# Graph network layers with edge gathers, windowed segment sums and normalisation

A Trainium2 kernel in raw Bass, and a series of changes to it. Each change is traced through the code, then its result is given.

The kernel runs five edge passes over 106250 edges, each preceded by work that stores a node table in DRAM. Each round of a pass handles 208 groups of 512 edges through four slots: Pool gathers table rows into `gat`, the vector engine builds one-hot matrices in `hot`, the tensor engine sums each group into PSUM bank 4 or 5, and `accumulate` adds a 64-column window into `acc`. In pass 0 the tensor engine also multiplies edge features, the vector engine adds them to the gathered rows, and ACT applies Relu into `hid`. Node stages walk ten chunks of 640 nodes with two alternating buffers. Semaphore counts order the engines against one another, and several are primed at the start so that the first slots or banks count as free.

## The inputs

The reference program's inputs, by name, type and shape:

~~~text
x: float32 [6250, 128]
src: int32 [106250]
dst: int32 [106250]
edge_attr_128: float32 [106250, 128]
edge_type_4: int32 [106250]
edge_weight: float32 [106250]
L0_gnn_u: float32 [64, 128]
L0_gnn_W1a: float32 [256, 256]
L0_gnn_b1a: float32 [256]
L0_gnn_W1b: float32 [256, 128]
L0_gnn_b1b: float32 [128]
L0_gnn_W2a: float32 [384, 256]
L0_gnn_b2a: float32 [256]
L0_gnn_W2b: float32 [256, 128]
L0_gnn_b2b: float32 [128]
L1_gnn_W: float32 [128, 128]
L1_gnn_b: float32 [128]
L1_gnn_Wr: float32 [128, 128]
L1_gnn_br: float32 [128]
L1_gnn_gamma: float32 [128]
L1_gnn_beta: float32 [128]
L2_gnn_W: float32 [128, 128]
L2_gnn_b: float32 [128]
L3_gnn_W1: float32 [4, 128, 128]
L3_gnn_root1: float32 [128, 128]
L3_gnn_b1: float32 [128]
L3_gnn_W2: float32 [4, 128, 128]
L3_gnn_root2: float32 [128, 128]
L3_gnn_b2: float32 [128]
~~~

## The kernel

This version passes the check below. Parts that the changes do not touch are left out, as marked.

~~~python
from contextlib import ExitStack
import numpy as np
import concourse.bass as bass
from concourse import mybir
P = 128
N = 6250
E = 106250
F = 128
HID = 256
RELS = 4
U = 4
SLOTS = 4
GE = U * P
ITERS = -(-E // (GE * SLOTS))
GROUPS = ITERS * SLOTS
TILES = GROUPS * U
EP = TILES * P
WIN = 64
WINDOWS = -(-N // WIN)
CT = 5
CH = CT * P
CHUNKS = -(-N // (2 * CH)) * 2
NP = CHUNKS * CH
NT = NP // P
SUB = CH // 2
ACC = NP + WIN
PRIME_SLOT = SLOTS
PRIME_BANK = 2
PRIME_PAIR = 4
EPS = 1e-5
# ... lines 31 to 34 left out
ALU = mybir.AluOpType
ACT = mybir.ActivationFunctionType
AX_X = mybir.AxisListType.X
def gnn(nc, x_rows, x_cols, src, dst, first, etype, eweight, ea_cols, u0, W1a, b1a, W1b, b1b, W2a, b2a, W2b, b2b,
        gW, gb, gWr, gbr, gamma, beta, mW, mb, rW1, rroot1, rb1, rW2, rroot2, rb2, out):
    with ExitStack() as ctx:
        def sb(name, shape, dt=F32):
            return ctx.enter_context(nc.sbuf_tensor(name, shape, dt))
        def sem(name):
            return ctx.enter_context(nc.semaphore(name))
        def sems(name, n):
            return [sem(f"{name}{i}") for i in range(n)]
        tables = [nc.dram_tensor("table_pre", [NP, HID], F32).ap(),
                  nc.dram_tensor("table_gcn", [NP, F], F32).ap(),
                  nc.dram_tensor("table_mean", [NP, F], F32).ap(),
                  nc.dram_tensor("table_rel1", [NP * RELS, F], F32).ap(),
                  nc.dram_tensor("table_rel2", [NP * RELS, F], F32).ap()]
        acc = sb("acc", [P, 3, ACC])
        rest = acc[:, 1, 0:NP]
        X = sb("X", [P, NT, F])
# ... lines 55 to 57 left out
        local = sb("local", [P, TILES])
        src_lo = sb("src_lo", [P, TILES])
        src_hi = sb("src_hi", [P, TILES])
        ew = sb("ew", [P, TILES])
        firstf = sb("firstf", [P, GROUPS])
        base = sb("base", [P, GROUPS])
        basei = sb("basei", [1, GROUPS], I32)
        slot_idx = sb("slot_idx", [P, SLOTS, U], I32)
        ident = sb("ident", [P, P])
        iota = sb("iota", [P, P])
        iota_b = sb("iota_b", [P, P], BF16)
        ones_b = sb("ones_b", [P, P], BF16)
        zeros_b = sb("zeros_b", [P, P], BF16)
# ... lines 71 to 85 left out
        MINL, MAXL, SLOW, FAST, STEP, WOFF, EPSC, NMEAN, SSQ, VAR, RSTD, SCALE, SHIFT, WMIN, WMAX, WNEG, RNDS, STDB, WMAXP, WNEGP = range(20)
# ... lines 87 to 94 left out
        work = sb("work", [P, 12800])
        def view(at, *shape):
            size = int(np.prod(shape))
            names = "abc"[:len(shape)]
# ... lines 99 to 124 left out
        bank = [ctx.enter_context(nc.psum_tensor(f"bank{i}", [P, 512], F32)) for i in range(8)]
        HIST = 6
# ... lines 127 to 136 left out
        STORED = 16 * CHUNKS // 2
# ... lines 138 to 140 left out
        def chunks(eng, body):
            body(0, 0, False)
            body(1, 1, False)
            with eng.Fori(1, CHUNKS // 2 - 1) as it:
                body(it * 2, 0, False)
                body(it * 2 + 1, 1, False)
            body(CHUNKS - 2, 0, False)
            body(CHUNKS - 1, 1, True)
        def later(k, n):
            return not isinstance(k, int) or k >= n
        def cols(k, sub=None):
            return bass.ds(k * CH, CH) if sub is None else bass.ds(k * CH + sub * SUB, SUB)
        def node_rows(table, k):
            return table.rearrange("(t p) c -> p t c", p=P)[:, bass.ds(k * CT, CT), :]
        xT0_ready = sems("xT0_ready", 2)
        y_done, y_added = sem("y_done"), sem("y_added")
        def start_sp(sp):
            sp.dma_start(w1a[:, :, :], W1a.rearrange("(c p) n -> p c n", p=P)).then_inc(s_weight, 16)
            sp.dma_start(b1a_row[:, :], b1a.partition_broadcast(P)).then_inc(s_weight, 16)
            def load(k, s, last):
                if later(k, 2):
                    sp.wait_ge(y_done, k - 1)
                sp.sem_inc(gate, 1)
                sp.dma_start(xT0[:, s, :], x_cols[:, cols(k)]).then_inc(xT0_ready[s], 16)
            chunks(sp, load)
        def start_act_loads(act):
            act.dma_start(staging_a, dst).then_inc(s_idx, 16)
            act.dma_start(staging_c, first.partition_broadcast(P)).then_inc(s_idx, 16)
            act.dma_start(srci[:, :], src).then_inc(s_idx, 16)
            act.dma_start(staging_b, etype).then_inc(s_idx, 16)
# ... lines 171 to 173 left out
            act.dma_start(bias[:, B2A0:B2A0 + 1], b2a[0:F].rearrange("(f o) -> f o", o=1)).then_inc(s_param, 16)
            act.dma_start(bias[:, B2A1:B2A1 + 1], b2a[F:HID].rearrange("(f o) -> f o", o=1)).then_inc(s_param, 16)
            act.dma_start(bias[:, U0:U0 + 1], u0.rearrange("(f o) -> f o", o=1)).then_inc(s_param, 16)
            act.dma_start(b2b_row[:, :], b2b.partition_broadcast(P)).then_inc(s_param, 16)
# ... lines 178 to 187 left out
        PARAMS = 16 * 23
        def start_pe(pe):
            pe.wait_ge(s_weight, 32)
            def body(k, s, last):
                pe.wait_ge(xT0_ready[s], (k - s) * 8 + 16)
                if later(k, 1):
                    pe.wait_ge(y_added, k * 3)
                for t in range(CT):
                    mm = pe.matmul(bank[t // 2][:, t % 2 * HID:(t % 2 + 1) * HID], xT0[:, s, t * P:(t + 1) * P],
                                   w1a[:, 0, :], start=True, stop=True)
                mm.then_inc(y_done, 1)
            chunks(pe, body)
        def start_dve_rows(dve):
            dve.wait_ge(s_weight, 32)
            def body(k, s, last):
                for b in range(3):
                    n = 2 if b < 2 else 1
                    dve.wait_ge(y_done, k + 1)
                    if later(k, 2):
                        dve.wait_ge(table_stored[0][s], (k - s) * 8)
                    dve.tensor_tensor(pre_rows[:, s, 2 * b:2 * b + n, :],
                                      bank[b][:, 0:n * HID].rearrange("p (t h) -> p t h", t=n),
                                      b1a_row[:, :].unsqueeze(1).broadcast_to([P, n, HID]), ALU.add).then_inc(y_added, 1)
            chunks(dve, body)
        def start_act_store(act):
            def body(k, s, last):
                act.wait_ge(y_added, k * 3 + 3)
                act.dma_start(node_rows(tables[0], k), pre_rows[:, s, :, :]).then_inc(table_stored[0][s], 16)
            chunks(act, body)
        def start_pool(pool):
            pool.iota(staging_d[:, 0:P], pattern=[[1, P]], base=0, channel_multiplier=0).then_inc(s_const, 1)
            pool.memset(ident[:, :], 0.0).then_inc(s_const, 1)
            pool.memset(ones_b[:, :], 1.0).then_inc(s_const, 1)
            pool.memset(zeros_b[:, :], 0.0).then_inc(s_const, 1)
            pool.memset(acc[:, :, :], 0.0).then_inc(s_const, 1)
            pool.memset(stat[:, EPSC:EPSC + 1], EPS).then_inc(s_const, 1)
            pool.wait_ge(s_const, 2)
            pool.affine_select(out=ident[:, :], in_=ident[:, :], compare_op=ALU.not_equal, fill=1.0, base=0,
                               pattern=[[-1, P]], channel_multiplier=1).then_inc(s_ident, 1)
            pool.wait_ge(s_vote, 3)
            RMAX = bass.bass_isa.ReduceOp.max
            pool.partition_all_reduce(stat[:, SLOW:SLOW + 1], stat[:, MAXL:MAXL + 1], P, RMAX).then_inc(s_all, 1)
            pool.partition_all_reduce(stat[:, WMAX:WMAX + 1], stat[:, WMAXP:WMAXP + 1], P, RMAX).then_inc(s_all, 1)
            pool.partition_all_reduce(stat[:, WNEG:WNEG + 1], stat[:, WNEGP:WNEGP + 1], P, RMAX).then_inc(s_all, 1)
        def start_dve(dve):
            n = [0]
            def done(ins):
                n[0] += 1
                ins.then_inc(s_prep, 1)
                dve.wait_ge(s_prep, n[0])
            dve.wait_ge(s_const, 6)
            done(dve.tensor_copy(iota[:, :], staging_d[:, 0:P]))
            done(dve.tensor_copy(iota_b[:, :], staging_d[:, 0:P]))
            dve.wait_ge(s_idx, 80)
            done(dve.tensor_copy(dstf[:, :], staging_a))
            done(dve.tensor_copy(firstf[:, :], staging_c))
            done(dve.tensor_tensor(local[:, :].rearrange("p (g u) -> p g u", u=U),
# ... lines 245 to 271 left out
        def load_rounds(eng):
            eng.wait_ge(s_rounds, 1)
            return eng.value_load(roundsi[0:1, 0:1], min_val=1, max_val=WINDOWS)
        def groups(eng, rounds, body, each_round=None):
            with eng.Fori(0, rounds) as r:
                if each_round:
                    each_round(r)
                with eng.Fori(0, ITERS) as it:
                    m = r * ITERS + it
                    body(it, m, m * SLOTS)
        def idx_of(p):
            return reli if p >= 3 else srci
        def pass_act_first(act, p, rounds):
            if p:
                act.wait_ge(idx_ready[p - 1], rounds * GROUPS + SLOTS)
                act.sem_inc(gate, 1)
            if p in (1, 2, 4):
                act.sem_inc(idx_ready[p], SLOTS)
                return
            for q in range(SLOTS):
                act.copy(slot_idx[:, q, :], idx_of(p)[:, q * U:(q + 1) * U]).then_inc(idx_ready[p], 1)
        def next_idx(act, p, it, m, q):
            act.wait_ge(gathered[p][q], (m + 1) * 16 * U)
            act.sem_inc(gate, 1)
            act.copy(slot_idx[:, q, :], idx_of(p)[:, bass.ds((it * SLOTS + SLOTS + q) * U, U)]).then_inc(idx_ready[p], 1)
        def pass_pool(pool, p, rounds):
            width = HID if p == 0 else F
# ... lines 299 to 301 left out
            def body(it, m, n):
                for q in range(SLOTS):
                    pool.wait_ge(idx_ready[p], n + q + 1)
                    pool.sem_inc(gate, 1)
                    if p == 0:
                        pool.wait_ge(relu_done, (n + q) * 2 + 2)
                    else:
                        pool.wait_ge(seg_done[p], n + q + 1)
                    pool.sem_inc(gate, 1)
                    for u in range(U):
                        pool.indirect_dma_start(
                            gat[:, q, u, 0:width], None, tables[p],
                            bass.IndirectOffsetOnAxis(ap=slot_idx[:, q, u:u + 1].bitcast(U32), axis=0),
                        ).then_inc(gathered[p][q], 16)
            groups(pool, rounds, body)
        def round_setup(dve, p, r):
            s = setup_step[p]
            dve.wait_ge(s, r * 4 + 1)
            dve.tensor_scalar(base[:, :], firstf[:, :], stat[:, FAST:FAST + 1], stat[:, WOFF:WOFF + 1],
                              ALU.mult, ALU.add).then_inc(s, 1)
            dve.wait_ge(s, r * 4 + 2)
            dve.tensor_tensor(local[:, :].rearrange("p (g u) -> p g u", u=U),
                              dstf[:, :].rearrange("p (g u) -> p g u", u=U),
                              base[:, :].unsqueeze(2).broadcast_to([P, GROUPS, U]), ALU.subtract).then_inc(s, 1)
            dve.tensor_copy(basei[:, :], base[0:1, :]).then_inc(s, 1)
            dve.wait_ge(s, r * 4 + 4)
            dve.tensor_tensor(stat[:, WOFF:WOFF + 1], stat[:, WOFF:WOFF + 1], stat[:, STEP:STEP + 1],
                              ALU.add).then_inc(s, 1)
        def load_bases(dve, it):
            return [dve.value_load(basei[0:1, bass.ds(it * SLOTS + q, 1)], min_val=0, max_val=NP) for q in range(SLOTS)]
        def one_hot(dve, p, it, n, q):
            dve.wait_ge(seg_done[p], n + q + 1)
            mine = local[:, bass.ds((it * SLOTS + q) * U, U)]
            ins = dve.tensor_tensor(hot[:, q, :].rearrange("p (u w) -> p u w", u=U),
                                    iota[:, 0:WIN].unsqueeze(1).broadcast_to([P, U, WIN]),
                                    mine.unsqueeze(2).broadcast_to([P, U, WIN]), ALU.is_equal)
            if p == 0:
# ... lines 339 to 341 left out
                for u in range(U):
                    ins = dve.tensor_scalar(hot_lo[:, q, u, :], iota_b[:, :],
                                            src_lo[:, bass.ds((it * SLOTS + q) * U + u, 1)], None, ALU.is_equal)
            ins.then_inc(hot_ready[p], 1)
        def weighted_hot(dve, p, it, n, q):
            dve.wait_ge(seg_done[p], n + q + 1)
            for u in range(U):
                t = (it * SLOTS + q) * U + u
                ins = dve.tensor_scalar(hot[:, q, u * WIN:(u + 1) * WIN], iota[:, 0:WIN], local[:, bass.ds(t, 1)],
                                        ew[:, bass.ds(t, 1)], ALU.is_equal, ALU.mult)
            ins.then_inc(hot_ready[p], 1)
        def accumulate(dve, p, at, n, q):
            planes = 3 if p == 0 else 1
            there = acc[:, 0:planes, bass.ds(at, WIN)]
            dve.wait_ge(seg_done[p], n + q + 1 + PRIME_SLOT)
            dve.wait_ge(accumulated[p], n + q + PRIME_BANK)
            dve.tensor_tensor(there, there, bank[4 + q % 2][:, 0:planes * WIN].rearrange("p (c w) -> p c w", c=planes),
                              ALU.add).then_inc(accumulated[p], 1)
        def pass_dve(dve, p, rounds):
            dve.sem_inc(accumulated[p], PRIME_BANK)
            dve.memset(stat[:, WOFF:WOFF + 1], 0.0).then_inc(setup_step[p], 1)
            if p == 0:
                dve.sem_inc(pre_added, PRIME_PAIR)
            else:
                dve.wait_ge(acc_zero[p], 1)
            def body(it, m, n):
                at = load_bases(dve, it)
                if p == 0:
                    for q in range(SLOTS):
                        one_hot(dve, p, it, n, q)
                        for h in range(2):
                            g = gat[:, q, 2 * h:2 * h + 2, :].rearrange("p u c -> p (u c)")
                            dve.wait_ge(gathered[p][q], (m + 1) * 16 * U)
                            dve.wait_ge(pre_done, (n + q) * 2 + h + 1 + 2 * SLOTS)
                            dve.tensor_tensor(g, g, bank[q % 2 * 2 + h][:, :], ALU.add).then_inc(pre_added, 1)
                        if q:
                            accumulate(dve, p, at[q - 1], n, q - 1)
                    accumulate(dve, p, at[SLOTS - 1], n, SLOTS - 1)
                else:
                    for q in range(SLOTS):
                        (weighted_hot if p >= 3 else one_hot)(dve, p, it, n, q)
                    for q in range(SLOTS):
                        accumulate(dve, p, at[q], n, q)
            def setup(r):
                round_setup(dve, p, r)
                dve.wait_ge(setup_step[p], r * 4 + 5)
                dve.sem_inc(gate, 1)
            with dve.Fori(0, rounds) as r:
                setup(r)
                with dve.Fori(0, ITERS) as it:
                    m = r * ITERS + it
                    body(it, m, m * SLOTS)
                if p == 0:
                    dve.wait_ge(hot_ready[0], (r + 1) * GROUPS)
                    dve.tensor_scalar(src_lo[:, :], src_lo[:, :], 0.0, -1.0, ALU.mult, ALU.add)
            dve.wait_ge(accumulated[p], rounds * GROUPS + PRIME_BANK)
            dve.sem_inc(pass_done[p], 1)
        def segment_sum(pe, p, n, q):
            pe.wait_ge(hot_ready[p], n + q + 1)
            pe.wait_ge(accumulated[p], n + q + 1)
            into = bank[4 + q % 2]
            if p:
                for u in range(U):
                    mm = pe.matmul(into[:, 0:WIN], gat[:, q, u, 0:F], hot[:, q, u * WIN:(u + 1) * WIN],
                                   start=(u == 0), stop=(u == U - 1))
            else:
                for c in range(2):
                    for u in range(U):
                        pe.matmul(into[:, c * WIN:(c + 1) * WIN], hid[:, q, u * HID + c * F:u * HID + (c + 1) * F],
                                  hot[:, q, u * WIN:(u + 1) * WIN], start=(u == 0), stop=(u == U - 1))
                upper = hot[:, q, :].bitcast(BF16).rearrange("p (u w t) -> p u w t", u=U, t=2)
                for u in range(U):
                    pe.matmul(into[:, 2 * WIN:3 * WIN], ones_b[:, :], upper[:, u, :, 1], start=(u == 0), stop=(u == U - 1))
                for u in range(U):
                    mm = pe.matmul(bank[HIST][:, 0:NT], hot_lo[:, q, u, :], hot_hi[:, q, u, :], start=False, stop=False,
                                   skip_group_check=True)
            mm.then_inc(seg_done[p], 1)
        def pass_pe(pe, p, rounds):
            pe.sem_inc(seg_done[p], PRIME_SLOT)
            if p == 0:
                pe.sem_inc(pre_done, 2 * SLOTS)
                pe.wait_ge(s_const, 6)
                pe.matmul(bank[HIST][:, 0:NT], zeros_b[:, :], zeros_b[:, 0:NT], start=True, stop=False, skip_group_check=True)
            def pre(m, n, q):
                pe.wait_ge(ea_ready[q], (m + 1) * 16)
                for h in range(2):
                    pe.wait_ge(pre_added, (n + q) * 2 + h + 1)
                    for j in range(2):
                        u = 2 * h + j
                        mm = pe.matmul(bank[q % 2 * 2 + h][:, j * HID:(j + 1) * HID], ea[:, q, u * P:(u + 1) * P],
                                       w1a[:, 1, :], start=True, stop=True)
                    mm.then_inc(pre_done, 1)
            def body(it, m, n):
                if p == 0:
                    for q in range(SLOTS):
                        pre(m, n, q)
                        if q:
                            pe.wait_ge(relu_done, (n + q - 1) * 2 + 2 + 2 * SLOTS)
                            segment_sum(pe, p, n, q - 1)
                    pe.wait_ge(relu_done, (n + SLOTS - 1) * 2 + 2 + 2 * SLOTS)
                    segment_sum(pe, p, n, SLOTS - 1)
                else:
                    for q in range(SLOTS):
                        pe.wait_ge(gathered[p][q], (m + 1) * 16 * U)
                        segment_sum(pe, p, n, q)
            groups(pe, rounds, body)
        def pass0_act(act, rounds):
            act.sem_inc(relu_done, 2 * SLOTS)
            pass_act_first(act, 0, rounds)
            act.preload_act_table(ACT.Relu)
            def body(it, m, n):
                for q in range(SLOTS):
                    for h in range(2):
                        act.wait_ge(pre_added, (n + q) * 2 + h + 1 + PRIME_PAIR)
                        act.wait_ge(seg_done[0], n + q + 1)
                        act.activation(hid[:, q, h * 2 * HID:(h + 1) * 2 * HID],
                                       gat[:, q, 2 * h:2 * h + 2, :].rearrange("p u c -> p (u c)"),
                                       ACT.Relu).then_inc(relu_done, 1)
                    next_idx(act, 0, it, m, q)
            groups(act, rounds, body)
        def pass_act(act, p, rounds):
            def body(it, m, n):
                for q in range(SLOTS):
                    next_idx(act, p, it, m, q)
            groups(act, rounds, body)
        def pass0_sp(sp, rounds):
            def body(it, m, n):
                for q in range(SLOTS):
                    sp.wait_ge(pre_done, (n + q) * 2 + 2)
                    sp.sem_inc(gate, 1)
                    sp.dma_start(ea[:, q, :], ea_cols[:, bass.ds((it * SLOTS + q) * GE, GE)]).then_inc(ea_ready[q], 16)
            groups(sp, rounds, body)
        def norm_stats(dve, step, k, s):
            for j in range(CT):
                ins = dve.bn_stats(bn[:, s, j, :], tsum[:, s, j, :])
            ins.then_inc(step, 1)
            dve.wait_ge(step, k * 4 + 1)
            dve.sem_inc(gate, 1)
            for j in range(CT):
                ins = dve.bn_aggr(mv[:, s * CT + j, :], bn[:, s, j, :])
            ins.then_inc(step, 1)
        def norm_root(act, step, root, k, s):
            act.wait_ge(step, k * 4 + 2)
            act.activation(std[:, s * CT:(s + 1) * CT], mv[:, s * CT:(s + 1) * CT, 1], ACT.Sqrt,
                           bias=stat[:, EPSC:EPSC + 1]).then_inc(root, 1)
        def norm_apply(dve, step, root, k, s, to):
            dve.wait_ge(root, k + 1)
            dve.reciprocal(rstd[:, s * CT:(s + 1) * CT], std[:, s * CT:(s + 1) * CT]).then_inc(step, 1)
            dve.wait_ge(step, k * 4 + 3)
            for j in range(CT):
                ins = dve.tensor_scalar(to(j), tsum[:, s, j, :], mv[:, s * CT + j, 0:1], rstd[:, s * CT + j:s * CT + j + 1],
                                        ALU.subtract, ALU.mult)
            ins.then_inc(step, 1)
        def x_row(k):
            return lambda j: X[:, bass.ds(k * CT + j, 1), :].rearrange("p o f -> p (o f)")
# ... lines 497 to 505 left out
        def add_x(dve, k, s, a, b, done):
            for t0, n, b_ in two_banks(a, b):
                dve.tensor_tensor(tsum[:, s, t0:t0 + n, :], b_.rearrange("p (t f) -> p t f", f=F),
                                  X[:, bass.ds(k * CT + t0, n), :], ALU.add).then_inc(done, 1)
        def clear_sums(pool, p, read):
            pool.wait_ge(read, CHUNKS)
            pool.sem_inc(gate, 1)
            pool.memset(acc[:, 0, :], 0.0).then_inc(acc_zero[p + 1], 1)
# ... lines 514 to 517 left out
        def node0_sp(sp):
            sp.wait_ge(pass_done[0], 1)
            def load(k, s, last):
                if later(k, 2):
                    sp.wait_ge(n0_hid, k - 1)
                sp.sem_inc(gate, 1)
                sp.dma_start(xT[:, s, :], x_cols[:, cols(k)]).then_inc(n0_xT[s], 16)
            chunks(sp, load)
        def node0_pool(pool):
            def store(k, s, last):
                if last:
                    clear_sums(pool, 0, n0_mean)
                pool.wait_ge(n0_rows, k + 1)
                pool.sem_inc(gate, 1)
                pool.dma_start(node_rows(tables[1], k), rows[:, s, :, :]).then_inc(table_stored[1][s], 16)
            chunks(pool, store)
        def node0_pe(pe):
            pe.wait_ge(s_param, PARAMS)
# ... lines 536 to 540 left out
            def agg(k, s):
                pe.wait_ge(n0_mean, k + 1)
                if later(k, 1):
                    pe.wait_ge(n0_aggT, k * 2)
# ... lines 545 to 549 left out
            def body(k, s, last):
                pe.wait_ge(n0_xT[s], (k - s) * 8 + 16)
                if later(k, 1):
                    pe.wait_ge(n0_relu, k * 4)
                for c in range(2):
                    for sub in range(2):
                        pe.matmul(bank[2 + 2 * c + sub][:, 0:SUB], w2a[:, 0, c * F:(c + 1) * F],
                                  xT[:, s, sub * SUB:(sub + 1) * SUB], start=True, stop=False)
                pe.wait_ge(n0_aggT, k * 2 + 2)
                for c in range(2):
                    for sub in range(2):
                        mm = pe.matmul(bank[2 + 2 * c + sub][:, 0:SUB], w2a[:, 1, c * F:(c + 1) * F],
                                       aggT[:, s, sub * SUB:(sub + 1) * SUB], start=False, stop=True)
                mm.then_inc(n0_hid, 1)
                if not last:
                    agg(k + 1, 1 - s)
                pe.wait_ge(n0_relu, k * 4 + 4)
                if later(k, 1):
                    pe.wait_ge(n0_sum, k * 2)
                else:
                    pe.wait_ge(n0_deg, 1)
                for t0, n, into in two_banks(6, 7):
                    for j in range(n):
                        for c in range(2):
                            at = c * CH + (t0 + j) * P
                            mm = pe.matmul(into[:, j * F:(j + 1) * F], h2T[:, s, at:at + P], w2b[:, c, :],
                                           start=(c == 0), stop=(c == 1))
                mm.then_inc(n0_out, 1)
            agg(0, 0)
            chunks(pe, body)
        def node0_act(act):
# ... lines 581 to 584 left out
            def body(k, s, last):
                act.wait_ge(n0_hid, k + 1)
                for c in range(2):
                    for sub in range(2):
                        act.activation(h2T[:, s, c * CH + sub * SUB:c * CH + (sub + 1) * SUB],
                                       bank[2 + 2 * c + sub][:, 0:SUB], ACT.Relu, bias=c2[:, c:c + 1]).then_inc(n0_relu, 1)
                norm_root(act, n0_step, n0_root, k, s)
                act.wait_ge(n0_step, k * 4 + 4)
                if later(k, 2):
                    act.wait_ge(table_stored[1][s], (k - s) * 8)
                act.sem_inc(gate, 1)
                for j in range(CT):
                    ins = act.activation(rows[:, s, j, :], x_row(k)(j), ACT.Copy, scale=dsc[:, bass.ds(k * CT + j, 1)])
                ins.then_inc(n0_rows, 1)
            chunks(act, body)
        def node0_dve(dve):
            dve.wait_ge(s_param, PARAMS)
            dve.wait_ge(n0_c2, 1)
            dve.tensor_tensor(c2[:, :], bank[7][:, 0:2], bias[:, B2A0:B2A1 + 1], ALU.add)
            dve.tensor_scalar(dsc[:, :], bank[HIST][:, 0:NT], 1.0, None, ALU.max).then_inc(n0_deg, 1)
            dve.wait_ge(n0_deg, 2)
            dve.reciprocal(dsc[:, :], dtmp[:, :]).then_inc(n0_deg, 1)
            def means(k, s):
                deg = acc[:, 2, cols(k)]
                dve.tensor_scalar(rdeg[:, s, :], deg, 1.0, None, ALU.max).then_inc(n0_pre, 1)
                dve.wait_ge(n0_pre, k * 4 + 1)
                dve.reciprocal(rdeg[:, s, :], rdeg[:, s, :]).then_inc(n0_pre, 1)
                dve.wait_ge(n0_pre, k * 4 + 2)
                dve.tensor_tensor(ratio[:, s, :], deg, rdeg[:, s, :], ALU.mult).then_inc(n0_pre, 1)
                dve.wait_ge(n0_pre, k * 4 + 3)
                dve.tensor_scalar(deg, rdeg[:, s, :], 1.0, None, ALU.mult).then_inc(n0_pre, 1)
                if later(k, 2):
                    dve.wait_ge(n0_agg, k - 1)
                for c in range(2):
                    ins = dve.tensor_tensor(mean[:, s, c * CH:(c + 1) * CH], acc[:, c, cols(k)], rdeg[:, s, :], ALU.mult)
                ins.then_inc(n0_mean, 1)
            def body(k, s, last):
                dve.wait_ge(n0_agg, k + 1)
                if later(k, 2):
                    dve.wait_ge(n0_hid, k - 1)
                for sub in range(2):
                    half = slice(sub * SUB, (sub + 1) * SUB)
                    dve.scalar_tensor_tensor(aggT[:, s, half], ratio[:, s, half], bias[:, B1B:B1B + 1], bank[sub][:, 0:SUB],
                                             ALU.mult, ALU.add).then_inc(n0_aggT, 1)
                if not last:
                    means(k + 1, 1 - s)
                dve.wait_ge(n0_out, k + 1)
                add_x(dve, k, s, 6, 7, n0_sum)
                dve.wait_ge(n0_sum, k * 2 + 2)
                dve.tensor_tensor(tsum[:, s, :, :], tsum[:, s, :, :], b2b_row[:, :].unsqueeze(1).broadcast_to([P, CT, F]),
                                  ALU.add).then_inc(n0_bias, 1)
                dve.wait_ge(n0_bias, k + 1)
                norm_stats(dve, n0_step, k, s)
                norm_apply(dve, n0_step, n0_root, k, s, x_row(k))
# ... lines 639 to 642 left out
            def body(k, s, last):
                pe.wait_ge(r1_row, k + 1)
                if later(k, 1):
                    pe.wait_ge(r1_xT, k * 2)
                turn(pe, lambda t: rows[:, s, t, :], 0, 1).then_inc(r1_turn, 1)
                pe.wait_ge(r1_xT, k * 2 + 2)
                if later(k, 1):
                    pe.wait_ge(r1_relu, k * 2)
                for sub in range(2):
                    mm = pe.matmul(bank[2 + sub][:, 0:SUB], w_res[:, :], xT[:, s, sub * SUB:(sub + 1) * SUB], start=True, stop=True)
                mm.then_inc(r1_mm, 1)
# ... lines 654 to 659 left out
            def body(k, s, last):
                if later(k, 2):
                    act.wait_ge(r1_turn, k - 1)
                    act.sem_inc(gate, 1)
                act.activation(rows[:, s, :, :], X[:, bass.ds(k * CT, CT), :], ACT.Copy).then_inc(r1_row, 1)
                act.wait_ge(r1_turn, k + 1)
                if later(k, 2):
                    act.wait_ge(r1_mm, k - 1)
                for t0, n, b in two_banks(0, 1):
                    act.activation(xT[:, s, t0 * P:(t0 + n) * P], b, ACT.Copy).then_inc(r1_xT, 1)
                act.wait_ge(r1_mm, k + 1)
                act.sem_inc(gate, 1)
                for sub in range(2):
                    act.activation(rest[:, cols(k, sub)], bank[2 + sub][:, 0:SUB], ACT.Relu,
                                   bias=bias[:, GBR:GBR + 1]).then_inc(r1_relu, 1)
# ... lines 675 to 682 left out
            def body(k, s, last):
                if later(k, 2):
                    act.wait_ge(n1_mean, k - 1)
                    act.sem_inc(gate, 1)
                act.activation(rdeg[:, s, :], acc[:, 2, cols(k)], ACT.Sqrt).then_inc(n1_rs, 1)
                if later(k, 1):
                    after(k - 1, 1 - s)
                if last:
                    after(k, s)
# ... lines 692 to 710 left out
            def body(k, s, last):
                pe.wait_ge(n1_mean, k + 1)
                if later(k, 2):
                    pe.wait_ge(n1_relu, k - 1)
                for sub in range(2):
                    mm = pe.matmul(bank[2 * s + sub][:, 0:SUB], w_gcn[:, :], mean[:, s, sub * SUB:(sub + 1) * SUB],
                                   start=True, stop=True)
                mm.then_inc(n1_mm, 1)
# ... lines 719 to 731 left out
            def body(k, s, last):
                if not last:
                    scaled(k + 1, 1 - s)
                dve.wait_ge(n1_relu, k + 1)
                dve.tensor_tensor(rest[:, cols(k)], rest[:, cols(k)], aggT[:, s, :], ALU.add).then_inc(n1_y, 1)
# ... lines 737 to 768 left out
        def node1_sp(sp):
            def store(k, s, last):
                sp.wait_ge(n1_step, k * 4 + 4)
                sp.sem_inc(gate, 1)
                sp.dma_start(node_rows(tables[2], k), X[:, bass.ds(k * CT, CT), :]).then_inc(table_stored[2][s], 16)
            chunks(sp, store)
        BY_ACT, BY_DVE = (0, 2), (1, 3, 4)
# ... lines 776 to 780 left out
        def rel_pe(pe, i, rel, k, s, parts):
            pe.wait_ge(rel.xT, k * parts + parts)
            for sub in range(2):
                mm = pe.matmul(bank[sub][:, 0:SUB], w_root[i][:, :], xT[:, s, sub * SUB:(sub + 1) * SUB], start=True, stop=True)
            mm.then_inc(rel.root_mm, 1)
            for t in range(CT):
# ... lines 787 to 791 left out
                pe.matmul(bank[3 + t][:, :], xT[:, s, t * P:(t + 1) * P], w_rel[i][:, :, :].rearrange("p r f -> p (r f)"),
                          start=True, stop=True).then_inc(rel.mm, 1)
        def rel_act(act, p, i, rel, k, s):
            act.wait_ge(rel.root_mm, k + 1)
# ... lines 796 to 801 left out
            for t in BY_ACT:
                act.wait_ge(rel.mm, k * CT + t + 1)
                act.activation(rel_rows[:, s, t, :], bank[3 + t][:, :], ACT.Copy).then_inc(rel.by_act, 1)
        def rel_dve(dve, p, rel, k, s):
            if later(k, 2):
                dve.wait_ge(table_stored[p][s], (k - s) * 8)
                dve.sem_inc(gate, 1)
            for t in BY_DVE:
                dve.wait_ge(rel.mm, k * CT + t + 1)
                dve.tensor_copy(rel_rows[:, s, t, :], bank[3 + t][:, :]).then_inc(rel.by_dve, 1)
        def rel_sp(sp, p, rel):
            def store(k, s, last):
# ... lines 814 to 823 left out
        def node2_pe(pe):
            pe.wait_ge(pass_done[2], 1)
            def product(k, s):
                pe.wait_ge(n2_mean, k + 1)
                if later(k, 2):
                    pe.wait_ge(n2_relu, k - 1)
                    pe.wait_ge(n2_min, (k - 1) * 2)
                for sub in range(2):
                    mm = pe.matmul(bank[2 * s + sub][:, 0:SUB], w_mean[:, :], mean[:, s, sub * SUB:(sub + 1) * SUB],
                                   start=True, stop=True)
                mm.then_inc(n2_mm, 1)
            def body(k, s, last):
                if not last:
                    product(k + 1, 1 - s)
                pe.wait_ge(n2_u, k + 1)
                if later(k, 2):
                    pe.wait_ge(n2_sum, k * 2 - 2)
                turn(pe, xT_tile(s), 4 + 2 * s, 5 + 2 * s).then_inc(n2_turn, 1)
# ... lines 842 to 850 left out
                rel_pe(pe, 0, rel1, k, s, 2)
            chunks(pe, relations)
        def node2_act(act):
            act.wait_ge(pass_done[2], 1)
            act.preload_act_table(ACT.Exp)
            def body(k, s, last):
                act.wait_ge(n2_min, k * 2 + 2)
                if later(k, 2):
                    act.wait_ge(n2_u, k - 1)
                for sub in range(2):
                    ins = act.activation(aggT[:, s, sub * SUB:(sub + 1) * SUB], bank[2 * s + sub][:, 0:SUB], ACT.Relu,
                                         bias=bias[:, MB:MB + 1])
                ins.then_inc(n2_relu, 1)
                act.activation(h2T[:, s, CH:2 * CH], h2T[:, s, 0:CH], ACT.Exp).then_inc(n2_exp, 1)
            chunks(act, body)
            act.wait_ge(n2_mv, CHUNKS)
            act.activation(std[:, :], mv[:, :, 1], ACT.Sqrt, bias=stat[:, EPSC:EPSC + 1]).then_inc(n2_std, 1)
            def relations(k, s, last):
                act.wait_ge(n2_turn2, k + 1)
                if later(k, 2):
                    act.wait_ge(rel1.mm, (k - 1) * CT)
                for t0, n, b in two_banks(0, 1):
                    act.activation(xT[:, s, t0 * P:(t0 + n) * P], b, ACT.Copy).then_inc(rel1.xT, 1)
                rel_act(act, 3, 0, rel1, k, s)
            chunks(act, relations)
        def node2_dve(dve):
            def means(k, s):
                if later(k, 2):
                    dve.wait_ge(n2_mm, k - 1)
                dve.tensor_tensor(mean[:, s, 0:CH], acc[:, 0, cols(k)], acc[:, 2, cols(k)], ALU.mult).then_inc(n2_mean, 1)
            def tail(k, s):
                dve.wait_ge(n2_turn, k + 1)
                for t0, n, b in two_banks(4 + 2 * s, 5 + 2 * s):
                    x_ = X[:, bass.ds(k * CT + t0, n), :]
                    dve.tensor_tensor(x_, b.rearrange("p (t f) -> p t f", f=F), x_, ALU.add).then_inc(n2_sum, 1)
                dve.wait_ge(n2_sum, k * 2 + 2)
                dve.sem_inc(gate, 1)
                for j in range(CT):
                    ins = dve.bn_stats(bn[:, s, j, :], x_row(k)(j))
                ins.then_inc(n2_bn, 1)
                dve.wait_ge(n2_bn, k * 2 + 1)
                dve.sem_inc(gate, 1)
                for j in range(CT):
                    ins = dve.bn_aggr(mv_slot[:, s, j, :], bn[:, s, j, :])
                ins.then_inc(n2_bn, 1)
                dve.wait_ge(n2_bn, k * 2 + 2)
                dve.tensor_scalar(mv[:, bass.ds(k * CT, CT), :], mv_slot[:, s, :, :], 1.0, None, ALU.mult).then_inc(n2_mv, 1)
            def body(k, s, last):
                dve.wait_ge(n2_mm, k + 1)
                if later(k, 2):
                    dve.wait_ge(n2_exp, k - 1)
                for sub in range(2):
                    dve.tensor_scalar(h2T[:, s, sub * SUB:(sub + 1) * SUB], bank[2 * s + sub][:, 0:SUB], bias[:, MB:MB + 1], 0.0,
                                      ALU.add, ALU.min).then_inc(n2_min, 1)
                if not last:
                    means(k + 1, 1 - s)
                dve.wait_ge(n2_exp, k + 1)
                if later(k, 2):
                    dve.wait_ge(n2_turn, k - 1)
                dve.scalar_tensor_tensor(xT[:, s, :], h2T[:, s, CH:2 * CH], -1.0, aggT[:, s, :], ALU.add,
                                         ALU.add).then_inc(n2_u, 1)
                if later(k, 1):
                    tail(k - 1, 1 - s)
                if last:
                    tail(k, s)
# ... lines 916 to 920 left out
            def applied(k, s):
# ... lines 922 to 925 left out
                for j in range(CT):
                    t = bass.ds(k * CT + j, 1)
                    ins = dve.tensor_scalar(rows[:, s, j, :], x_row(k)(j), mv[:, t, 0:1].rearrange("p o c -> p (o c)"), rstd[:, t],
                                            ALU.subtract, ALU.mult)
                ins.then_inc(n2_row, 1)
            def relations(k, s, last):
                if not last:
# ... lines 933 to 936 left out
        def node2_pool(pool):
            clear_sums(pool, 2, n2_mean)
            def keep(k, s, last):
                pool.wait_ge(n2_row, k + 1)
                pool.sem_inc(gate, 1)
                pool.tensor_copy(X[:, bass.ds(k * CT, CT), :], rows[:, s, :, :]).then_inc(n2_kept, 1)
            chunks(pool, keep)
        n3_sum = sem("n3_sum")
        def node3_dve(dve):
            def summed(k, s):
                if later(k, 2):
                    dve.wait_ge(rel2.xT, k - 1)
                dve.tensor_tensor(h2T[:, s, 0:CH], acc[:, 0, cols(k)], rest[:, cols(k)], ALU.add).then_inc(n3_sum, 1)
            def body(k, s, last):
                if not last:
                    summed(k + 1, 1 - s)
                rel_dve(dve, 4, rel2, k, s)
            summed(0, 0)
            chunks(dve, body)
        def node3_act(act):
            act.wait_ge(pass_done[3], 1)
            def body(k, s, last):
                act.wait_ge(n3_sum, k + 1)
                if later(k, 2):
                    act.wait_ge(rel2.mm, (k - 1) * CT)
                act.activation(xT[:, s, :], h2T[:, s, 0:CH], ACT.Relu).then_inc(rel2.xT, 1)
                rel_act(act, 4, 1, rel2, k, s)
            chunks(act, body)
        def node3_pe(pe):
            pe.wait_ge(pass_done[3], 1)
            def body(k, s, last):
                if later(k, 1):
                    pe.wait_ge(rel2.root, k * 2)
                rel_pe(pe, 1, rel2, k, s, 1)
# ... lines 971 to 975 left out
        def node4_dve(dve):
            def summed(k, s):
                if later(k, 2):
                    dve.wait_ge(n4_turn, k - 1)
                dve.tensor_tensor(xT[:, s, :], acc[:, 0, cols(k)], rest[:, cols(k)], ALU.add).then_inc(n4_u, 1)
            def body(k, s, last):
                if not last:
                    summed(k + 1, 1 - s)
                dve.wait_ge(n4_turn, k + 1)
                add_x(dve, k, s, 2 * s, 2 * s + 1, n4_sum)
                dve.wait_ge(n4_sum, k * 2 + 2)
                norm_stats(dve, n4_step, k, s)
                if later(k, 2):
                    dve.wait_ge(out_stored[s], (k - s) * 8)
                    dve.sem_inc(gate, 1)
                norm_apply(dve, n4_step, n4_root, k, s, lambda j: rows[:, s, j, :])
# ... lines 992 to 994 left out
            def body(k, s, last):
                pe.wait_ge(n4_u, k + 1)
                if later(k, 2):
                    pe.wait_ge(n4_sum, k * 2 - 2)
                turn(pe, xT_tile(s), 2 * s, 2 * s + 1).then_inc(n4_turn, 1)
# ... lines 1000 to 1002 left out
            def body(k, s, last):
                norm_root(act, n4_step, n4_root, k, s)
            chunks(act, body)
        def node4_sp(sp):
            def store(k, s, last):
                sp.wait_ge(n4_step, k * 4 + 4)
                sp.sem_inc(gate, 1)
                sp.dma_start(node_rows(out, k), rows[:, s, :, :]).then_inc(out_stored[s], 16)
            chunks(sp, store)
            for s in out_stored:
                sp.wait_ge(s, STORED)
        @block.sync
        def _(sp):
# ... lines 1016 to 1086 left out
def kernel(x, src, dst, edge_attr_128, edge_type_4, edge_weight, **w):
# ... lines 1088 to 1114 left out
    args = {name: nc.dram_tensor(name, a.shape, mybir.dt.from_np(a.dtype), kind="ExternalInput").ap()
            for name, a in arrays.items()}
    out = nc.dram_tensor("out", (NP, F), F32, kind="ExternalOutput").ap()
# ... lines 1118 to 1121 left out
~~~

## The check

Each version is built for the chip and then run in the instruction-level simulator with its race detector on. The run must end, and the outputs must be finite and agree with the reference within bounds. A version can fail by a data race (a PSUM bank conflict among them), a semaphore race, a deadlock, NaN or inf, wrong values, a read of memory that it has not written, or a refusal by the build. The simulator fills memory that was never written with NaN and refuses most reads of bytes that still belong to an earlier tile.

## Change 1, to the kernel above

~~~diff
--- before.py
+++ after.py
@@ -468,7 +468,6 @@
             def body(it, m, n):
                 for q in range(SLOTS):
                     sp.wait_ge(pre_done, (n + q) * 2 + 2)
-                    sp.sem_inc(gate, 1)
                     sp.dma_start(ea[:, q, :], ea_cols[:, bass.ds((it * SLOTS + q) * GE, GE)]).then_inc(ea_ready[q], 16)
             groups(sp, rounds, body)
         def norm_stats(dve, step, k, s):
@@ -476,7 +475,6 @@
                 ins = dve.bn_stats(bn[:, s, j, :], tsum[:, s, j, :])
             ins.then_inc(step, 1)
             dve.wait_ge(step, k * 4 + 1)
-            dve.sem_inc(gate, 1)
             for j in range(CT):
                 ins = dve.bn_aggr(mv[:, s * CT + j, :], bn[:, s, j, :])
             ins.then_inc(step, 1)
~~~

The change removes the `gate` increments that stood between a wait and the work behind it in `pass0_sp` and `norm_stats`. Two things are to be checked: whether the load into `ea` still starts only after `pre_done` shows the slot has been read, and whether `bn_aggr` still reads `bn` only after the `bn_stats` writes counted by `step` have landed.

`pass_pe` primes `pre_done` with 2 * SLOTS = 8, and `pre` raises it twice per group. Write g for `n + q`: the load of group g waits for 2g + 2. Groups 0 to 3 need at most 8 and pass on the priming. Group 4 needs 10, which the second half of group 0 supplies, and in general the load waits for group g - 4, the last reader of the same `ea` slot. The Trainium skill's page "TensorE: Matmul & The Clock Gate" has matmuls complete in program order, so the increment on the last matmul of a half covers the earlier ones. SP performs the wait before it dispatches the DMA, with or without the `gate` increment.

In `norm_stats` each chunk takes four counts of `step`: one here for `bn_stats`, one for `bn_aggr`, and two in `norm_apply`. The increment to `k * 4 + 1` sits on the fifth `bn_stats`. `dve.wait_ge(step, k * 4 + 1)` stands directly before the `bn_aggr` loop, so that semaphore wait makes the writes to `bn` visible before they are read.

Verdict: it passes the check.

Result: the version passed the check.

## Change 2, to the kernel above

This one passes the check and is taken as given; a later change starts from it.

~~~diff
--- before.py
+++ after.py
@@ -353,8 +353,8 @@
         def accumulate(dve, p, at, n, q):
             planes = 3 if p == 0 else 1
             there = acc[:, 0:planes, bass.ds(at, WIN)]
-            dve.wait_ge(seg_done[p], n + q + 1 + PRIME_SLOT)
-            dve.wait_ge(accumulated[p], n + q + PRIME_BANK)
+            dve.wait_ge(seg_done[p], n + (q + 1 + PRIME_SLOT))
+            dve.wait_ge(accumulated[p], n + (q + PRIME_BANK))
             dve.tensor_tensor(there, there, bank[4 + q % 2][:, 0:planes * WIN].rearrange("p (c w) -> p c w", c=planes),
                               ALU.add).then_inc(accumulated[p], 1)
         def pass_dve(dve, p, rounds):
~~~

## Change 3, on top of change 2

~~~diff
--- before.py
+++ after.py
@@ -17,6 +17,7 @@
 EP = TILES * P
 WIN = 64
 WINDOWS = -(-N // WIN)
+LAG = 2
 CT = 5
 CH = CT * P
 CHUNKS = -(-N // (2 * CH)) * 2
@@ -61,7 +62,7 @@
         ew = sb("ew", [P, TILES])
         firstf = sb("firstf", [P, GROUPS])
         base = sb("base", [P, GROUPS])
-        basei = sb("basei", [1, GROUPS], I32)
+        basei = sb("basei", [1, GROUPS + SLOTS], I32)
         slot_idx = sb("slot_idx", [P, SLOTS, U], I32)
         ident = sb("ident", [P, P])
         iota = sb("iota", [P, P])
@@ -214,6 +215,7 @@
                 act.wait_ge(y_added, k * 3 + 3)
                 act.dma_start(node_rows(tables[0], k), pre_rows[:, s, :, :]).then_inc(table_stored[0][s], 16)
             chunks(act, body)
+        CONSTANTS = 7
         def start_pool(pool):
             pool.iota(staging_d[:, 0:P], pattern=[[1, P]], base=0, channel_multiplier=0).then_inc(s_const, 1)
             pool.memset(ident[:, :], 0.0).then_inc(s_const, 1)
@@ -221,6 +223,7 @@
             pool.memset(zeros_b[:, :], 0.0).then_inc(s_const, 1)
             pool.memset(acc[:, :, :], 0.0).then_inc(s_const, 1)
             pool.memset(stat[:, EPSC:EPSC + 1], EPS).then_inc(s_const, 1)
+            pool.memset(basei[:, :], 0).then_inc(s_const, 1)
             pool.wait_ge(s_const, 2)
             pool.affine_select(out=ident[:, :], in_=ident[:, :], compare_op=ALU.not_equal, fill=1.0, base=0,
                                pattern=[[-1, P]], channel_multiplier=1).then_inc(s_ident, 1)
@@ -235,7 +238,7 @@
                 n[0] += 1
                 ins.then_inc(s_prep, 1)
                 dve.wait_ge(s_prep, n[0])
-            dve.wait_ge(s_const, 6)
+            dve.wait_ge(s_const, CONSTANTS)
             done(dve.tensor_copy(iota[:, :], staging_d[:, 0:P]))
             done(dve.tensor_copy(iota_b[:, :], staging_d[:, 0:P]))
             dve.wait_ge(s_idx, 80)
@@ -323,12 +326,13 @@
             dve.tensor_tensor(local[:, :].rearrange("p (g u) -> p g u", u=U),
                               dstf[:, :].rearrange("p (g u) -> p g u", u=U),
                               base[:, :].unsqueeze(2).broadcast_to([P, GROUPS, U]), ALU.subtract).then_inc(s, 1)
-            dve.tensor_copy(basei[:, :], base[0:1, :]).then_inc(s, 1)
+            dve.tensor_copy(basei[:, LAG:LAG + GROUPS], base[0:1, :]).then_inc(s, 1)
             dve.wait_ge(s, r * 4 + 4)
             dve.tensor_tensor(stat[:, WOFF:WOFF + 1], stat[:, WOFF:WOFF + 1], stat[:, STEP:STEP + 1],
                               ALU.add).then_inc(s, 1)
         def load_bases(dve, it):
-            return [dve.value_load(basei[0:1, bass.ds(it * SLOTS + q, 1)], min_val=0, max_val=NP) for q in range(SLOTS)]
+            return nc.values_load_multi_w_load_instructions(
+                basei[0:1, bass.ds(it * SLOTS, SLOTS)], engines=[mybir.EngineType.DVE], min_val=0, max_val=NP)[1]
         def one_hot(dve, p, it, n, q):
             dve.wait_ge(seg_done[p], n + q + 1)
             mine = local[:, bass.ds((it * SLOTS + q) * U, U)]
@@ -364,33 +368,31 @@
                 dve.sem_inc(pre_added, PRIME_PAIR)
             else:
                 dve.wait_ge(acc_zero[p], 1)
-            def body(it, m, n):
+            step = weighted_hot if p >= 3 else one_hot
+            def body(r, it, first=False):
+                m = r * ITERS + it
+                n = m * SLOTS
                 at = load_bases(dve, it)
-                if p == 0:
-                    for q in range(SLOTS):
-                        one_hot(dve, p, it, n, q)
+                for q in range(SLOTS):
+                    step(dve, p, it, n, q)
+                    if not first or q >= LAG:
+                        accumulate(dve, p, at[q], n, q - LAG)
+                    if p == 0:
                         for h in range(2):
                             g = gat[:, q, 2 * h:2 * h + 2, :].rearrange("p u c -> p (u c)")
                             dve.wait_ge(gathered[p][q], (m + 1) * 16 * U)
                             dve.wait_ge(pre_done, (n + q) * 2 + h + 1 + 2 * SLOTS)
                             dve.tensor_tensor(g, g, bank[q % 2 * 2 + h][:, :], ALU.add).then_inc(pre_added, 1)
-                        if q:
-                            accumulate(dve, p, at[q - 1], n, q - 1)
-                    accumulate(dve, p, at[SLOTS - 1], n, SLOTS - 1)
-                else:
-                    for q in range(SLOTS):
-                        (weighted_hot if p >= 3 else one_hot)(dve, p, it, n, q)
-                    for q in range(SLOTS):
-                        accumulate(dve, p, at[q], n, q)
-            def setup(r):
+            with dve.Fori(0, rounds) as r:
                 round_setup(dve, p, r)
                 dve.wait_ge(setup_step[p], r * 4 + 5)
                 dve.sem_inc(gate, 1)
-            with dve.Fori(0, rounds) as r:
-                setup(r)
-                with dve.Fori(0, ITERS) as it:
-                    m = r * ITERS + it
-                    body(it, m, m * SLOTS)
+                body(r, 0, True)
+                with dve.Fori(1, ITERS) as it:
+                    body(r, it)
+                at = load_bases(dve, ITERS)
+                for q in range(LAG):
+                    accumulate(dve, p, at[q], (r + 1) * GROUPS, q - LAG)
                 if p == 0:
                     dve.wait_ge(hot_ready[0], (r + 1) * GROUPS)
                     dve.tensor_scalar(src_lo[:, :], src_lo[:, :], 0.0, -1.0, ALU.mult, ALU.add)
~~~

The change delays each `accumulate` by `LAG` groups, shifts and widens `basei` to match, clears it with a Pool memset, and loads four bases at once. Two things are to be checked: whether every `basei` column that `load_bases` reads is written and belongs to the group being accumulated, and whether the waits among `segment_sum`, `accumulate` and `pre` can always be met in the new order.

`basei` has 208 + 4 = 212 columns. The Pool memset clears all of them as the seventh raise of `s_const`, and `dve.wait_ge(s_const, CONSTANTS)` asks for all seven before `round_setup` copies the bases into columns 2 to 209. `load_bases(dve, it)` reads columns 4 * it to 4 * it + 3, so `at[q]` belongs to group 4 * it + q - 2, the one that `q - LAG` selects. Columns 0, 1, 210 and 211 hold zeros and feed no `accumulate`. A round makes 2 + 51 * 4 + 2 = 208 updates.

With g for `n + q`, the vector engine at step g builds `hot` g, accumulates g - 2, and in pass 0 adds g. `segment_sum` g - 2 needs `accumulated` at g - 1; with 2 primed, that is the update of g - 4, made at step g - 2. Its Relu needs the adds of that step too. `pre` g needs the adds of g - 2, and the `segment_sum` in front of it is g - 1 at most, needing step g - 1. Every vector step waits only for work fed by earlier steps.

Verdict: it passes the check.

Result: the version passed the check.

## Change 4, on top of change 3

~~~diff
--- before.py
+++ after.py
@@ -215,7 +215,6 @@
                 act.wait_ge(y_added, k * 3 + 3)
                 act.dma_start(node_rows(tables[0], k), pre_rows[:, s, :, :]).then_inc(table_stored[0][s], 16)
             chunks(act, body)
-        CONSTANTS = 7
         def start_pool(pool):
             pool.iota(staging_d[:, 0:P], pattern=[[1, P]], base=0, channel_multiplier=0).then_inc(s_const, 1)
             pool.memset(ident[:, :], 0.0).then_inc(s_const, 1)
@@ -223,7 +222,6 @@
             pool.memset(zeros_b[:, :], 0.0).then_inc(s_const, 1)
             pool.memset(acc[:, :, :], 0.0).then_inc(s_const, 1)
             pool.memset(stat[:, EPSC:EPSC + 1], EPS).then_inc(s_const, 1)
-            pool.memset(basei[:, :], 0).then_inc(s_const, 1)
             pool.wait_ge(s_const, 2)
             pool.affine_select(out=ident[:, :], in_=ident[:, :], compare_op=ALU.not_equal, fill=1.0, base=0,
                                pattern=[[-1, P]], channel_multiplier=1).then_inc(s_ident, 1)
@@ -238,7 +236,7 @@
                 n[0] += 1
                 ins.then_inc(s_prep, 1)
                 dve.wait_ge(s_prep, n[0])
-            dve.wait_ge(s_const, CONSTANTS)
+            dve.wait_ge(s_const, 6)
             done(dve.tensor_copy(iota[:, :], staging_d[:, 0:P]))
             done(dve.tensor_copy(iota_b[:, :], staging_d[:, 0:P]))
             dve.wait_ge(s_idx, 80)
@@ -425,28 +423,36 @@
                 pe.wait_ge(s_const, 6)
                 pe.matmul(bank[HIST][:, 0:NT], zeros_b[:, :], zeros_b[:, 0:NT], start=True, stop=False, skip_group_check=True)
             def pre(m, n, q):
-                pe.wait_ge(ea_ready[q], (m + 1) * 16)
+                slot = q % SLOTS
+                pe.wait_ge(ea_ready[slot], (m + q // SLOTS + 1) * 16)
                 for h in range(2):
                     pe.wait_ge(pre_added, (n + q) * 2 + h + 1)
                     for j in range(2):
                         u = 2 * h + j
-                        mm = pe.matmul(bank[q % 2 * 2 + h][:, j * HID:(j + 1) * HID], ea[:, q, u * P:(u + 1) * P],
+                        mm = pe.matmul(bank[q % 2 * 2 + h][:, j * HID:(j + 1) * HID], ea[:, slot, u * P:(u + 1) * P],
                                        w1a[:, 1, :], start=True, stop=True)
                     mm.then_inc(pre_done, 1)
+            def body0(r, it, last=False):
+                m = r * ITERS + it
+                n = m * SLOTS
+                for q in range(SLOTS):
+                    pe.wait_ge(relu_done, (n + q) * 2 + 2 + 2 * SLOTS)
+                    segment_sum(pe, p, n, q)
+                    if not last or q + LAG < SLOTS:
+                        pre(m, n, q + LAG)
             def body(it, m, n):
-                if p == 0:
-                    for q in range(SLOTS):
-                        pre(m, n, q)
-                        if q:
-                            pe.wait_ge(relu_done, (n + q - 1) * 2 + 2 + 2 * SLOTS)
-                            segment_sum(pe, p, n, q - 1)
-                    pe.wait_ge(relu_done, (n + SLOTS - 1) * 2 + 2 + 2 * SLOTS)
-                    segment_sum(pe, p, n, SLOTS - 1)
-                else:
-                    for q in range(SLOTS):
-                        pe.wait_ge(gathered[p][q], (m + 1) * 16 * U)
-                        segment_sum(pe, p, n, q)
-            groups(pe, rounds, body)
+                for q in range(SLOTS):
+                    pe.wait_ge(gathered[p][q], (m + 1) * 16 * U)
+                    segment_sum(pe, p, n, q)
+            if p:
+                groups(pe, rounds, body)
+            else:
+                with pe.Fori(0, rounds) as r:
+                    for q in range(LAG):
+                        pre(r * ITERS, r * GROUPS, q)
+                    with pe.Fori(0, ITERS - 1) as it:
+                        body0(r, it)
+                    body0(r, ITERS - 1, True)
         def pass0_act(act, rounds):
             act.sem_inc(relu_done, 2 * SLOTS)
             pass_act_first(act, 0, rounds)
~~~

The change lets the tensor engine run `pre` `LAG` groups ahead of `segment_sum` in pass 0, and removes the memset of `basei` with its `s_const` count. Two things are to be checked: whether the waits on `ea_ready`, `pre_added` and `relu_done` can be met and protect each slot and bank, and whether every `basei` column that `load_bases` reads has been written.

`pre` g, with g for `n + q`, waits for `pre_added` at 2g + h + 1; with 4 primed, that is half h of group g - 2, the last user of its bank. Slot g % 4 of `ea` has had g // 4 + 1 loads when `ea_ready[slot]` reaches `(m + q // SLOTS + 1) * 16`, and SP reloads it only after `pre` g. Within a round the `segment_sum` just ahead of `pre` g is g - 2, whose Relu needs the adds of g - 2, and these precede vector step g. Those waits can be met and protect slots and banks.

`basei` has 212 columns. With the memset gone, `round_setup` fills it by `dve.tensor_copy(basei[:, LAG:LAG + GROUPS], base[0:1, :])`, columns 2 to 209. `body(r, 0, True)` then calls `load_bases(dve, 0)`, which loads columns 0 to 3, and columns 0 and 1 are unwritten. `load_bases(dve, ITERS)` has the same fault with columns 210 and 211, but comes after it. `first` keeps `at[0]` and `at[1]` out of `accumulate`, so on a chip they would address nothing; the simulator's rule on unwritten memory is what breaks.

Verdict: it reads memory that it has not written, or goes out of bounds.

Result: the version read memory that it had not written, or went out of bounds.

~~~text
RuntimeError: Attempt to read data for sbuf tensor basei (id: 17) accessed memory that's partially uninitialized
~~~

## Change 5, on top of change 3

~~~diff
--- before.py
+++ after.py
@@ -422,31 +422,39 @@
             pe.sem_inc(seg_done[p], PRIME_SLOT)
             if p == 0:
                 pe.sem_inc(pre_done, 2 * SLOTS)
-                pe.wait_ge(s_const, 6)
+                pe.wait_ge(s_const, CONSTANTS)
                 pe.matmul(bank[HIST][:, 0:NT], zeros_b[:, :], zeros_b[:, 0:NT], start=True, stop=False, skip_group_check=True)
             def pre(m, n, q):
-                pe.wait_ge(ea_ready[q], (m + 1) * 16)
+                slot = q % SLOTS
+                pe.wait_ge(ea_ready[slot], (m + q // SLOTS + 1) * 16)
                 for h in range(2):
                     pe.wait_ge(pre_added, (n + q) * 2 + h + 1)
                     for j in range(2):
                         u = 2 * h + j
-                        mm = pe.matmul(bank[q % 2 * 2 + h][:, j * HID:(j + 1) * HID], ea[:, q, u * P:(u + 1) * P],
+                        mm = pe.matmul(bank[q % 2 * 2 + h][:, j * HID:(j + 1) * HID], ea[:, slot, u * P:(u + 1) * P],
                                        w1a[:, 1, :], start=True, stop=True)
                     mm.then_inc(pre_done, 1)
+            def body0(r, it, last=False):
+                m = r * ITERS + it
+                n = m * SLOTS
+                for q in range(SLOTS):
+                    pe.wait_ge(relu_done, (n + q) * 2 + 2 + 2 * SLOTS)
+                    segment_sum(pe, p, n, q)
+                    if not last or q + LAG < SLOTS:
+                        pre(m, n, q + LAG)
             def body(it, m, n):
-                if p == 0:
-                    for q in range(SLOTS):
-                        pre(m, n, q)
-                        if q:
-                            pe.wait_ge(relu_done, (n + q - 1) * 2 + 2 + 2 * SLOTS)
-                            segment_sum(pe, p, n, q - 1)
-                    pe.wait_ge(relu_done, (n + SLOTS - 1) * 2 + 2 + 2 * SLOTS)
-                    segment_sum(pe, p, n, SLOTS - 1)
-                else:
-                    for q in range(SLOTS):
-                        pe.wait_ge(gathered[p][q], (m + 1) * 16 * U)
-                        segment_sum(pe, p, n, q)
-            groups(pe, rounds, body)
+                for q in range(SLOTS):
+                    pe.wait_ge(gathered[p][q], (m + 1) * 16 * U)
+                    segment_sum(pe, p, n, q)
+            if p:
+                groups(pe, rounds, body)
+            else:
+                with pe.Fori(0, rounds) as r:
+                    for q in range(LAG):
+                        pre(r * ITERS, r * GROUPS, q)
+                    with pe.Fori(0, ITERS - 1) as it:
+                        body0(r, it)
+                    body0(r, ITERS - 1, True)
         def pass0_act(act, rounds):
             act.sem_inc(relu_done, 2 * SLOTS)
             pass_act_first(act, 0, rounds)
~~~

The change lets the tensor engine run `pre` `LAG` groups ahead of `segment_sum` in pass 0, and raises the `s_const` wait in `pass_pe` to `CONSTANTS`. Two things are to be checked: whether `s_const` reaches `CONSTANTS` with `zeros_b` written by then, and whether the waits on `ea_ready`, `pre_added` and `relu_done` can be met and protect each slot and bank in the new order.

Pool raises `s_const` once each for the iota, `ident`, `ones_b`, `zeros_b`, `acc`, the `EPSC` column and `basei`: seven instructions, all issued before Pool's first wait. `CONSTANTS` is 7, so the wait in `pass_pe` can be met without help from the tensor engine. It passes only when all seven have completed, the memset of `zeros_b` among them, before the matmul that clears `bank[HIST]`.

The tensor order is now `pre` 0, `pre` 1, then `segment_sum` g followed by `pre` g + 2. One round issues 2 + 51 * 4 + 2 = 208 `pre` calls. `pre` g waits for `pre_added` at 2g + h + 1; with 4 primed, that frees its bank of group g - 2. The `ea_ready` count equals 16 times the loads made into slot g % 4, and SP refills the slot only after `pre` g. `segment_sum` g - 2, ahead of `pre` g, needs both Relus of g - 2 through `relu_done` (8 primed), `hot` g - 2 and the update of g - 4. All of these are fed by vector step g - 2 or earlier, and the `segment_sum` g - 1 ahead of a later round's first `pre` by step g - 1, so step g never waits on itself.

Verdict: it passes the check.

Result: the version passed the check.
